# Fused GroupNorm and windowed attention in raw Bass: when the projection may reuse its PSUM accumulators in the last block

A Trainium2 kernel in raw Bass, reviewed for correctness before it was run.

## The reference

~~~python
import numpy as np
import jax
import jax.numpy as jnp
def _softmax(x, axis=-1):
    return jax.nn.softmax(x, axis=axis)
def _gelu(x):
    return jax.nn.gelu(x, approximate=True)
def _silu(x):
    return jax.nn.silu(x)
def _sigmoid(x):
    return jax.nn.sigmoid(x)
def _layernorm(x, axis=-1, eps=1e-05):
    m = jnp.mean(x, axis=axis, keepdims=True)
    v = jnp.var(x, axis=axis, keepdims=True)
    return (x - m) / jnp.sqrt(v + eps)
def _scatter_add(tgt, idx, src, axis=0):
    return tgt.at[idx].add(src)
def _segment_sum(src, seg, n):
    return jax.ops.segment_sum(src, seg, n)
kernel_name = 'mk_conv_preact_d1_conv_nhwc384_r2_fe2ccc'
def setup_inputs(seed: int=0):
    np.random.seed(seed)
    _w = jnp.asarray
    def _rec_inputs():
        import jax
        import jax.numpy as jnp
        _gk = jax.random.key(seed)
        x = -0.0001204 + 0.9999 * jax.random.normal(jax.random.fold_in(_gk, 1), (8, 56, 88, 192), jnp.float32)
        return x
    x = _rec_inputs()
    def _L0_conv_setup():
        import jax, jax.numpy as jnp
        import numpy as np
        WH, WW = (7, 11)
        NUM_HEADS = 8
        key = jax.random.key(seed)
        ks = jax.random.split(key, 5)
        B, H, W, C = (8, 56, 88, 192)
        x = jax.random.normal(ks[0], (B, H, W, C), dtype=jnp.float32)
        s = 1.0 / np.sqrt(C)
        qkv_w = jax.random.normal(ks[1], (C, 3 * C), dtype=jnp.float32) * s
        qkv_b = jax.random.normal(ks[2], (3 * C,), dtype=jnp.float32) * 0.02
        proj_w = jax.random.normal(ks[3], (C, C), dtype=jnp.float32) * s
        proj_b = jax.random.normal(ks[4], (C,), dtype=jnp.float32) * 0.02
        return {'x': x, 'qkv_w': qkv_w, 'qkv_b': qkv_b, 'proj_w': proj_w, 'proj_b': proj_b}
    _L0_conv_all = _L0_conv_setup()
    _L0_conv_in = {k: v for k, v in _L0_conv_all.items() if k in ('qkv_w', 'qkv_b', 'proj_w', 'proj_b')}
    del _L0_conv_all
    return {'x': x, 'L0_conv_qkv_w': _L0_conv_in['qkv_w'], 'L0_conv_qkv_b': _L0_conv_in['qkv_b'], 'L0_conv_proj_w': _L0_conv_in['proj_w'], 'L0_conv_proj_b': _L0_conv_in['proj_b']}
def reference(x, L0_conv_qkv_w, L0_conv_qkv_b, L0_conv_proj_w, L0_conv_proj_b):
    import jax
    import jax.numpy as jnp
    def _L0_conv_ref(x, qkv_w, qkv_b, proj_w, proj_b):
        import jax, jax.numpy as jnp
        import numpy as np
        WH, WW = (7, 11)
        NUM_HEADS = 8
        B, H, W, C = x.shape
        Wh, Ww = (WH, WW)
        nh = NUM_HEADS
        hd = C // nh
        pad_h = (Wh - H % Wh) % Wh
        pad_w = (Ww - W % Ww) % Ww
        xp = jnp.pad(x, ((0, 0), (0, pad_h), (0, pad_w), (0, 0)))
        Hp, Wp = (xp.shape[1], xp.shape[2])
        nH, nW = (Hp // Wh, Wp // Ww)
        xw = xp.reshape(B, nH, Wh, nW, Ww, C).transpose(0, 1, 3, 2, 4, 5)
        Bnw = B * nH * nW
        N = Wh * Ww
        xw = xw.reshape(Bnw, N, C)
        qkv = xw @ qkv_w + qkv_b
        q, k, v = jnp.split(qkv, 3, axis=-1)
        q = q.reshape(Bnw, N, nh, hd).transpose(0, 2, 1, 3)
        k = k.reshape(Bnw, N, nh, hd).transpose(0, 2, 1, 3)
        v = v.reshape(Bnw, N, nh, hd).transpose(0, 2, 1, 3)
        attn = jnp.einsum('bhnd,bhmd->bhnm', q, k) / jnp.sqrt(jnp.float32(hd)).astype(q.dtype)
        attn = jax.nn.softmax(attn, axis=-1)
        out = jnp.einsum('bhnm,bhmd->bhnd', attn, v)
        out = out.transpose(0, 2, 1, 3).reshape(Bnw, N, C)
        out = out @ proj_w + proj_b
        out = out.reshape(B, nH, nW, Wh, Ww, C).transpose(0, 1, 3, 2, 4, 5).reshape(B, Hp, Wp, C)
        if pad_h or pad_w:
            out = out[:, :H, :W, :]
        return out
    def _gn(v, G=32, eps=1e-05):
        B_, H_, W_, C_ = v.shape
        g = v.reshape(B_, H_, W_, G, C_ // G)
        m = jnp.mean(g, axis=(1, 2, 4), keepdims=True)
        s = jnp.var(g, axis=(1, 2, 4), keepdims=True)
        return ((g - m) / jnp.sqrt(s + eps)).reshape(v.shape)
    def _ln_c(v, eps=1e-06):
        m = jnp.mean(v, axis=-1, keepdims=True)
        s = jnp.var(v, axis=-1, keepdims=True)
        return (v - m) / jnp.sqrt(s + eps)
    def _ln_t(v, eps=1e-05):
        m = jnp.mean(v, axis=-1, keepdims=True)
        s = jnp.var(v, axis=-1, keepdims=True)
        return (v - m) / jnp.sqrt(s + eps)
    def _to_tokens(v):
        B_, H_, W_, C_ = v.shape
        return v.reshape(B_, H_ * W_, C_)
    def _from_tokens(t, like):
        return t.reshape(like.shape)
    x = x + _L0_conv_ref(_gn(x), L0_conv_qkv_w, L0_conv_qkv_b, L0_conv_proj_w, L0_conv_proj_b)
    return x
_drawn_inputs = setup_inputs
def setup_inputs(seed=0):
    import zlib
    import numpy as np
    out = dict(_drawn_inputs(seed))
    spreads = {}
    factors = {'L0_conv_qkv_b': 2.72, 'L0_conv_proj_b': 2.989}
    for name, (base, spread) in spreads.items():
        noise = np.random.default_rng([zlib.crc32(name.encode()), seed]).standard_normal(out[name].shape)
        drawn = base * np.exp(spread * noise) if base else spread * noise
        out[name] = jnp.asarray(drawn.astype(out[name].dtype))
    for name, factor in factors.items():
        out[name] = (out[name] * factor).astype(out[name].dtype)
    return out
~~~

## The kernel before

This version failed with a data race:

~~~text
PsumBankConflict: PSUM bank conflict (core 0): PE WRITE(ps_b) and the earlier DVE READ(ps_b) both use PSUM bank 7, partitions 0-31, and nothing orders them: the earlier instruction is DVE instruction #2227 and engine PE is only synchronized with DVE instructions through #2226. Two engines may not access one 2048-byte PSUM bank within the same 32-partition quadrant at the same time, reads included and whether or not their bytes overlap (here partitions 0-111 on DVE and 0-111 on PE): the bank is one single-ported RAM per partition and the hardware does not arbitrate. On trn2 the NEFF runs to completion and NRT reports TRAINIUM_NC_ERROR_TYPE_PSUM_COLLISION (NRT_EXEC_COMPLETED_WITH_ERR, code 1004), a colliding read can return corrupted data and a colliding Activation or DVE write is mostly dropped; measured for every pairing of a PE write, an Activation read or write and a DVE read or write in one block, clean across quadrants and across banks. Order the two with a semaphore wait, or put them on different banks. (neuron-cc's scheduler fences such pairs, in a pass concourse does not run; Tile serializes the accesses to each PSUM bank.)
[cut]
~~~

~~~python
import math
from contextlib import ExitStack
import concourse.bass as bass
from concourse import mybir
F32 = mybir.dt.float32
F16 = mybir.dt.float16
BF16 = mybir.dt.bfloat16
ALU = mybir.AluOpType
ACT = mybir.ActivationFunctionType
AXIS = mybir.AxisListType
RMAX = bass.bass_isa.ReduceOp.max
BATCH, HEIGHT, WIDTH, CH = 8, 56, 88, 192
WIN_H, WIN_W = 7, 11
TOK = WIN_H * WIN_W
TOKE = TOK + 1
HEADS, HD = 8, 24
GROUPS, GCH = 32, 6
EPS = 1e-5
NWC = WIDTH // WIN_W
STRIPS = 2
ROWS = STRIPS * WIN_H
PART = ROWS * NWC
BLOCKS = BATCH * HEIGHT // ROWS
BLOCKS_IMG = HEIGHT // ROWS
WINS = STRIPS * NWC
PAIRS = WINS // 2
N_PAIRS = BLOCKS * PAIRS
PAIRS_IMG = BLOCKS_IMG * PAIRS
TILES = WIN_W
COLS = WINS * TOK
CA, CB = 128, CH - 128
ROW_G, NG, NJ = 32, 4, 2
AUG = HD + 1
FULL = 128
PAD = FULL - TOK
NUM = 4 * TOK
HALF = 2 * WIN_W
N_PART = HALF * GCH // 2
SAMPLES = 4 * PART
DEN_P, DEN_F = 44, 28
STEP_TILES = [(0, 2), (2, 2), (4, 2), (6, 1), (7, 1), (8, 1), (9, 1), (10, 1)]
PIECES = [(0, 4), (4, 3), (7, 2), (9, 2)]
STAT_PIECES = [(0, 6), (6, 5)]
X_LEAD = PAIRS + 2
SPLIT_LEAD = X_LEAD + 1
NORM_LEAD = SPLIT_LEAD + 1
AV_LAG = 1
NUM_LAG = 2
INV_LAG = 4
BACK_LAG = 5
O_LAG = 8
P_LAG = PAIRS + O_LAG
FIRST, END = -NORM_LEAD, N_PAIRS + P_LAG
V_BUFS, NUM_BUFS, DEN_BUFS, INV_BUFS, ROW_BUFS = 4, 8, 4, 4, 8
AUG_ONE = 32768.0
MARGIN = 4.0
BIAS_ROOM = 64.0
LOG_SHIFT = math.log(64.0)
A_HI, B_HI2, A_LO, B_LO1 = range(4)
STAT = 512 - 4 * GROUPS
HI2, LO, ONE = CH, CH + CB, 2 * CH + CB
def exists(index, limit=N_PAIRS):
    return 0 <= index < limit
def stat_groups(slot):
    out = []
    for g in range(1, BATCH):
        base = g * PAIRS_IMG
        for h, first in ((0, base - 53), (1, base - 37)):
            for n in range(GROUPS):
                at = first + n // 2
                if at < FIRST:
                    at = FIRST + (2 * (at - first) + n % 2) // 4
                if at == slot:
                    out.append((g, h, n))
    return out
M1, DEV, SQ, DEV2, M2, ROOT, NEWTON, RSTD = 21, 20, 19, 18, 17, 16, 15, 14
def image_at(slot, lead):
    g, r = divmod(slot + lead, PAIRS_IMG)
    return g if r == 0 and 1 <= g < BATCH else None
def window_attention(nc, x, qkv_w, qkv_b, proj_w, proj_b, out):
    x_rows = x.rearrange("b (s r) (w c) d -> (b s) (r w) (c d)", r=ROWS, c=WIN_W)
    x_blk = x.rearrange("b (s r) (w c) d -> (b s) w r (c d)", r=ROWS, c=WIN_W)
    out_blk = out.rearrange("b (s r) (w c) d -> (b s) w r (c d)", r=ROWS, c=WIN_W)
    den_dram = nc.dram_tensor("den_dram", (ROW_BUFS, NG, NUM), F32, kind="Internal").ap()
    with ExitStack() as ctx:
        def sb(name, shape, dt=F32):
            return ctx.enter_context(nc.sbuf_tensor(name, shape, dt))
        def sem(name):
            return ctx.enter_context(nc.semaphore(name))
        ident = sb("ident", [128, 128])
        ident16 = sb("ident16", [128, 128], F16)
        ident_aug = sb("ident_aug", [TOK, TOK], BF16)
        ones = sb("ones", [128, 128])
        wA, wB, wB_lo = sb("wA", [CA, 3 * CH]), sb("wB", [128, 3 * CH]), sb("wB_lo", [128, 3 * CH])
        bias_in, bias_lo = sb("bias_in", [128, 3 * CH]), sb("bias_lo", [128, 3 * CH])
        p32 = sb("p32", [128, NJ, CH])
        W = ("hiA", "loA", "B", "Bb")
        wqk = {k: sb(f"wqk_{k}", [128, 4, NG, ROW_G], F16) for k in W}
        wv = {k: sb(f"wv_{k}", [128, CH], F16) for k in W}
        wp_hi, wp_lo = sb("wp_hi", [128, NJ, CH], F16), sb("wp_lo", [128, NJ, CH], F16)
        bp, bp_hi, bp_lo = sb("bp", [128, CH]), sb("bp_hi", [1, CH], F16), sb("bp_lo", [1, CH], F16)
        big_parts, big_own, big = sb("big_parts", [128, 4, 3]), sb("big_own", [128, 4]), sb("big", [128, 4])
        big_inv, bp_big, scale_inv = sb("big_inv", [128, 4]), sb("bp_big", [128, 1]), sb("scale_inv", [128, 1])
        exp_scale, out_scale, exp_shift = sb("exp_scale", [128, 1]), sb("out_scale", [128, 1]), sb("exp_shift", [128, 1])
        x_stat = [sb(f"x_stat{h}", [PART, HALF, CH]) for h in range(2)]
        stat6 = [sb(f"stat6_{p}", [PART, 2, GROUPS, 6]) for p in range(2)]
        mean_all, rstd_all = sb("mean_all", [PART, BATCH * GROUPS]), sb("rstd_all", [PART, BATCH * GROUPS])
        st_sum, st_var, half_power = sb("st_sum", [PART, GROUPS]), sb("st_var", [PART, GROUPS]), sb("half_power", [PART, GROUPS])
        st_root, newton = sb("st_root", [PART, GROUPS]), sb("newton", [PART, GROUPS])
        st_dev, st_sq = sb("st_dev", [PART, 2, GROUPS, 2]), sb("st_sq", [PART, 2, GROUPS, 2])
        x_norm = [sb(f"x_norm{p}", [PART, TILES, CH]) for p in range(2)]
        x_split = [sb(f"x_split{p}", [PART, TILES, 4 * CA], F16) for p in range(2)]
        y_blk = [sb(f"y_blk{p}", [PART, TILES, CH]) for p in range(2)]
        xT = [sb(f"xT{p}", [128, 4, COLS + PAD], F16) for p in range(2)]
        oT_hi = [sb(f"oT_hi{p}", [128, NJ, TILES, PART], F16) for p in range(2)]
        oT_lo = [sb(f"oT_lo{p}", [128, NJ, TILES, PART], F16) for p in range(2)]
        def sb_qk(name):
            return sb(name, [128, 4 * TOKE + PAD], F16)
        q_hi, q_lo = sb_qk("q_hi"), sb_qk("q_lo")
        k_hi = [sb_qk(f"k_hi{p}") for p in range(2)]
        k_lo = [sb_qk(f"k_lo{p}") for p in range(2)]
        v_all = [sb(f"v_all{p}", [TOK, 2 * HEADS, ROW_G]) for p in range(V_BUFS)]
        neg_max = sb("neg_max", [TOK, 4, NG, ROW_G], BF16)
        probs = [sb(f"probs{p}", [TOK, NG, 4 * TOK]) for p in range(2)]
        num = [sb(f"num{p}", [128, NUM]) for p in range(NUM_BUFS)]
        den = [sb(f"den{p}", [DEN_P, DEN_F]) for p in range(DEN_BUFS)]
        inv = [sb(f"inv{p}", [DEN_P, DEN_F]) for p in range(DEN_BUFS)]
        inv_all = [sb(f"inv_all{p}", [128, NUM]) for p in range(INV_BUFS)]
        o32 = [sb(f"o32_{p}", [128, NUM]) for p in range(2)]
        ps_s = ctx.enter_context(nc.psum_tensor("ps_s", [128, NG, 512], F32))
        ps_q = ctx.enter_context(nc.psum_tensor("ps_q", [128, 512], F32))
        ps_k = ctx.enter_context(nc.psum_tensor("ps_k", [128, 512], F32))
        ps_a = ctx.enter_context(nc.psum_tensor("ps_a", [128, 512], F32))
        ps_b = ctx.enter_context(nc.psum_tensor("ps_b", [128, 512], F32))
        ps_k16 = ps_k[:, :].bitcast(F16)
        pe_scores, pe_scoresT, pe_max = sem("pe_scores"), sem("pe_scoresT"), sem("pe_max_added")
        pe_q, pe_k, pe_v = sem("pe_q"), sem("pe_k"), sem("pe_v")
        pe_av, pe_proj, pe_xT = sem("pe_av"), sem("pe_proj"), sem("pe_xT")
        act_k, act_exp, act_xT, act_v = sem("act_k"), sem("act_exp"), sem("act_xT"), sem("act_v")
        act_num, act_oT, act_x = sem("act_num"), sem("act_oT"), sem("act_x")
        dve_max, dve_q_hi, dve_q, dve_k = sem("dve_max"), sem("dve_q_hi"), sem("dve_q"), sem("dve_k")
        dve_inv, dve_out = sem("dve_inv"), sem("dve_out")
        pool_o, pool_oT, pool_x = sem("pool_o"), sem("pool_oT"), sem("pool_x")
        dve_centred0, dve_norm0, pool_dup = sem("dve_centred0"), sem("dve_norm0"), sem("pool_dup")
        pool_centred, pool_norm = sem("pool_centred"), sem("pool_norm")
        dma_den = [sem(f"dma_den{p}") for p in range(DEN_BUFS)]
        dma_inv = [sem(f"dma_inv{p}") for p in range(DEN_BUFS)]
        dma_inv_all = [sem(f"dma_inv_all{p}") for p in range(INV_BUFS)]
        dma_x = [[sem(f"dma_x{p}_{k}") for k in range(len(PIECES))] for p in range(2)]
        dma_y = [[sem(f"dma_y{p}_{k}") for k in range(len(PIECES))] for p in range(2)]
        dma_out = [[sem(f"dma_out{p}_{k}") for k in range(len(PIECES))] for p in range(2)]
        dma_stat = [sem(f"dma_stat{p}") for p in range(2)]
        dma_w, dma_rows, dma_bias = sem("dma_w"), sem("dma_rows"), sem("dma_bias")
        pool_const, setup_w, weights_big = sem("pool_const"), sem("setup_w"), sem("weights_big")
        setup_chain, stat_read, stat_dev = sem("setup_chain"), sem("stat_read"), sem("stat_dev")
        pe_mean, pe_var, stat_var, pool_root = sem("pe_mean"), sem("pe_var"), sem("stat_var"), sem("pool_root")
        stats_done = sem("stats_done")
        def reach(eng, semaphore, count):
            if count > 0:
                eng.wait_ge(semaphore, count)
        def parity(s):
            return (s // PAIRS) % 2
        def piece(buf, k):
            t0, n = PIECES[k]
            return buf[:, t0:t0 + n, :].rearrange("p c d -> p (c d)")
        def piece_of(rows, c, k):
            t0, n = PIECES[k]
            return rows[c, :, :, t0 * CH:(t0 + n) * CH]
        def stat_landed(g):
            return 16 * (2 * min(g + 1, 2) + 4 * max(g - 1, 0))
        def x_step(bufs, s):
            t0, n = STEP_TILES[s % PAIRS]
            return bufs[parity(s)][:, t0:t0 + n, :]
        def xT_tokens(buf, c):
            return xT[buf][:, :, 0:COLS].rearrange("p k (v c r) -> p k v c r", v=WINS, c=WIN_W)[:, :, :, c, :]
        def xT_psum(c):
            at = 4 * c * PART
            return ps_k16[:, at:at + 4 * PART].rearrange("p (k v r) -> p k v r", k=4, v=WINS)
        def oT_tokens(t, s):
            at = (s % PAIRS) * 2 * WIN_H
            return t[parity(s)][:, :, :, at:at + 2 * WIN_H].rearrange("p j c t -> p (j c) t")
        def y_bank(r):
            return ps_q if r >= N_PAIRS - PAIRS and r % 2 else ps_b
        def by_column(t):
            return t[:, 0:NUM].rearrange("p (a t) -> p a t", t=2 * WIN_H)
        def scores():
            return ps_s[0:TOK, :, 0:4 * TOKE].rearrange("p g (a n) -> p g a n", a=4)[:, :, :, 0:TOK]
        def heads(t):
            return t[:, 0:4 * TOKE].rearrange("p (a n) -> p a n", a=4)[:, :, 0:TOK]
        def of_image(table, g):
            return table[:, g * GROUPS:(g + 1) * GROUPS]
        block = ctx.enter_context(nc.Block())
        @block.sync
        def _(sp):
            sp.wait_ge(pool_const, 3)
            p_rows = proj_w.rearrange("(j g d) c -> g d j c", g=NG, d=HD)
            for g in range(NG):
                sp.dma_start(p32[ROW_G * g:ROW_G * g + HD, :, :], p_rows[g, :, :, :]).then_inc(dma_rows, 16)
            b_row = qkv_b.rearrange("(a c) -> a c", a=1)
            for row in (CB, CB + ROW_G):
                sp.dma_start(bias_in[row:row + 1, :], b_row).then_inc(dma_rows, 16)
            sp.wait_ge(setup_w, 1)
            sp.dma_start(wp_hi[HD:HD + 1, 0, :], bp_hi[:, :]).then_inc(dma_bias, 16)
            sp.dma_start(wp_hi[ROW_G + HD:ROW_G + HD + 1, 0, :], bp_lo[:, :]).then_inc(dma_bias, 16)
            for i in range(FIRST, END):
                p = i - NUM_LAG
                if exists(p):
                    sp.wait_ge(act_num, p + 1)
                    reach(sp, dve_inv, p - DEN_BUFS + 1)
                    sp.dma_start(den[p % DEN_BUFS][:, :], num[p % NUM_BUFS][HD:128:ROW_G, :]).then_inc(dma_den[p % DEN_BUFS], 16)
                d = i - INV_LAG
                if exists(d):
                    sp.wait_ge(dve_inv, d + 1)
                    reach(sp, pool_o, d - ROW_BUFS + 1)
                    sp.dma_start(den_dram[d % ROW_BUFS, :, :].rearrange("g (a e) -> (g a) e", e=DEN_F), inv[d % DEN_BUFS][:, :])\
                        .then_inc(dma_inv[d % DEN_BUFS], 16)
                b = i - BACK_LAG
                if exists(b):
                    sp.wait_ge(dma_inv[b % DEN_BUFS], 16 * (b // DEN_BUFS + 1))
                    reach(sp, pool_o, b - INV_BUFS + 1)
                    for g in range(NG):
                        sp.dma_start(inv_all[b % INV_BUFS][ROW_G * g:ROW_G * (g + 1), :],
                                     den_dram[b % ROW_BUFS, g:g + 1, :].broadcast_to([ROW_G, NUM]))\
                            .then_inc(dma_inv_all[b % INV_BUFS], 16)
                c, r = divmod(i - 5, PAIRS)
                if r % 2 == 0 and 0 <= c < BLOCKS:
                    k = r // 2
                    reach(sp, dma_out[c % 2][k], 16 * (c // 2))
                    sp.dma_start(piece(y_blk[c % 2], k), piece_of(x_blk, c, k)).then_inc(dma_y[c % 2][k], 16)
                for h in range(2):
                    g, r = divmod(i + 67 - 16 * h, PAIRS_IMG)
                    if r % 3 == 0 and r <= 9 and 2 <= g < BATCH:
                        n, k = divmod(r // 3, 2)
                        t0, tiles = STAT_PIECES[k]
                        sp.wait_ge(stat_read, 2 * g + h - 1)
                        sp.dma_start(x_stat[h][:, n * TILES + t0:n * TILES + t0 + tiles, :].rearrange("p c d -> p (c d)"),
                                     x_rows[g * BLOCKS_IMG + 2 * h + n, :, t0 * CH:(t0 + tiles) * CH]).then_inc(dma_stat[h], 16)
            for p in range(2):
                for k in range(len(PIECES)):
                    sp.wait_ge(dma_out[p][k], 16 * (BLOCKS // 2))
        @block.gpsimd
        def _(pool):
            nc.gpsimd.memset(p32[:, :, :], 0.0).then_inc(pool_const, 1)
            nc.gpsimd.memset(bias_in[:, :], 0.0).then_inc(pool_const, 1)
            nc.gpsimd.memset(ident[:, :], 0.0).then_inc(pool_const, 1)
            nc.gpsimd.memset(ones[:, :], 1.0).then_inc(pool_const, 1)
            nc.gpsimd.memset(half_power[:, :], -0.5).then_inc(pool_const, 1)
            pool.wait_ge(pool_const, 5)
            nc.gpsimd.affine_select(out=ident[:, :], in_=ident[:, :], compare_op=ALU.not_equal, fill=1.0,
                                    base=0, pattern=[[-1, 128]], channel_multiplier=1).then_inc(pool_const, 1)
            for p in range(2):
                nc.gpsimd.memset(x_split[p][:, :, ONE:], 1.0)
            pool.wait_ge(weights_big, 1)
            nc.gpsimd.partition_all_reduce(big[:, :], big_own[:, :], 128, RMAX).then_inc(weights_big, 1)
            def root(g):
                pool.wait_ge(stat_var, g + 1)
                nc.gpsimd.tensor_tensor(st_root[:, :], st_var[:, :], half_power[:, :], ALU.pow).then_inc(pool_root, 1)
            root(0)
            def of_group(table, g, n):
                return of_image(table, g).unsqueeze(1).unsqueeze(3).broadcast_to([PART, n, GROUPS, GCH])
            for i in range(FIRST, END):
                o = i - O_LAG
                if exists(o):
                    pool.wait_ge(dma_inv_all[o % INV_BUFS], NG * 16 * (o // INV_BUFS + 1))
                    nc.gpsimd.tensor_tensor(o32[o % 2][:, :], num[o % NUM_BUFS][:, :], inv_all[o % INV_BUFS][:, :], ALU.mult)\
                        .then_inc(pool_o, 1)
                n = i + NORM_LEAD
                if exists(n) and n >= PAIRS:
                    g = n // PAIRS_IMG
                    if n % PAIRS_IMG == 0 or n == PAIRS:
                        pool.wait_ge(stats_done, g + 1)
                    if n % 2 == 0:
                        pool.wait_ge(dma_x[parity(n)][n % PAIRS // 2], 16 * (n // PAIRS // 2 + 1))
                    tiles = STEP_TILES[n % PAIRS][1]
                    x4 = x_step(x_norm, n).rearrange("p c (g k) -> p c g k", k=GCH)
                    nc.gpsimd.tensor_tensor(x4, x4, of_group(mean_all, g, tiles), ALU.subtract).then_inc(pool_centred, 1)
                    pool.wait_ge(pool_centred, n - PAIRS + 1)
                    nc.gpsimd.tensor_tensor(x4, x4, of_group(rstd_all, g, tiles), ALU.mult).then_inc(pool_norm, 1)
                x_s = i + SPLIT_LEAD
                if exists(x_s):
                    pool.wait_ge(act_x, x_s + 1)
                    xs = x_step(x_split, x_s)
                    nc.gpsimd.tensor_copy(xs[:, :, HI2:LO], xs[:, :, CA:CH])
                    nc.gpsimd.tensor_tensor(xs[:, :, LO:ONE], x_step(x_norm, x_s), xs[:, :, 0:CH], ALU.subtract)\
                        .then_inc(pool_x, 1)
                if exists(o):
                    pool.wait_ge(act_oT, o + 1)
                    nc.gpsimd.tensor_tensor(oT_tokens(oT_lo, o), by_column(o32[o % 2]), oT_tokens(oT_hi, o),
                                            ALU.subtract).then_inc(pool_oT, 1)
                g = image_at(i, ROOT)
                if g is not None:
                    root(g)
        @block.scalar
        def _(act):
            nc.scalar.dma_start(wA[:, :], qkv_w[0:CA, :]).then_inc(dma_w, 16)
            nc.scalar.dma_start(wB[0:CB, :], qkv_w[CA:CH, :]).then_inc(dma_w, 16)
            nc.scalar.dma_start(wB[CB:128, :], qkv_w[CA:CH, :]).then_inc(dma_w, 16)
            nc.scalar.dma_start(bp[:, :], proj_b.rearrange("(a c) -> a c", a=1).broadcast_to([128, CH])).then_inc(dma_w, 16)
            def load_half(g, h):
                reach(act, stat_read, 2 * g + h - 1)
                for n in range(2):
                    nc.scalar.dma_start(x_stat[h][:, n * TILES:(n + 1) * TILES, :].rearrange("p c d -> p (c d)"),
                                        x_rows[g * BLOCKS_IMG + 2 * h + n, :, :], max_dma_last_dim=2112)\
                        .then_inc(dma_stat[h], 16)
            def load_x(c, k):
                reach(act, pool_x, PAIRS * (c - 2) + 2 * k + 2)
                nc.scalar.dma_start(piece(x_norm[c % 2], k), piece_of(x_blk, c, k)).then_inc(dma_x[c % 2][k], 16)
            def store_y(c, k):
                act.wait_ge(dve_out, PAIRS * c + 2 * k + 2)
                nc.scalar.dma_start(piece_of(out_blk, c, k), piece(y_blk[c % 2], k)).then_inc(dma_out[c % 2][k], 16)
            for h in range(2):
                load_half(0, h)
            for c in range(2):
                for k in range(len(PIECES)):
                    load_x(c, k)
            load_half(1, 0)
            load_half(1, 1)
            for i in range(FIRST, END):
                p = i - NUM_LAG
                if exists(p):
                    act.wait_ge(pe_av, p + 1)
                    reach(act, pool_o, p - NUM_BUFS + 1)
                    nc.scalar.activation(num[p % NUM_BUFS][:, :], ps_a[:, 0:NUM], ACT.Copy).then_inc(act_num, 1)
                x_s = i - 1 + X_LEAD
                if exists(x_s):
                    act.wait_ge(pe_xT, x_s + 1)
                    t0, n = STEP_TILES[x_s % PAIRS]
                    for c in range(n):
                        last = nc.scalar.activation(xT_tokens(parity(x_s), t0 + c), xT_psum(c), ACT.Copy)
                    last.then_inc(act_xT, 1)
                x_s = i + SPLIT_LEAD
                if exists(x_s):
                    if x_s < PAIRS:
                        act.wait_ge(dve_norm0, 1)
                    else:
                        act.wait_ge(pool_norm, x_s - PAIRS + 1)
                    nc.scalar.activation(x_step(x_split, x_s)[:, :, 0:CH], x_step(x_norm, x_s), ACT.Copy)\
                        .then_inc(act_x, 1)
                v = i + 1
                if exists(v):
                    act.wait_ge(pe_v, v + 1)
                    nc.scalar.activation(v_all[v % V_BUFS][:, :, 0:HD],
                                         ps_a[0:TOK, 0:2 * CH].rearrange("p (h d) -> p h d", d=HD), ACT.Copy)\
                        .then_inc(act_v, 1)
                k = i + 1
                if exists(k):
                    act.wait_ge(pe_k, k + 1)
                    nc.scalar.activation(heads(k_hi[k % 2]), heads(ps_k), ACT.Copy).then_inc(act_k, 1)
                o = i - O_LAG
                if exists(o):
                    act.wait_ge(pool_o, o + 1)
                    reach(act, pe_proj, o // PAIRS * PAIRS - PAIRS)
                    nc.scalar.activation(oT_tokens(oT_hi, o), by_column(o32[o % 2]), ACT.Copy).then_inc(act_oT, 1)
                if exists(i):
                    act.wait_ge(pe_scoresT, i + 1)
                    reach(act, pe_av, i - 1)
                    nc.scalar.activation(probs[i % 2][:, :, :].rearrange("p g (a n) -> p g a n", a=4), scores(),
                                         ACT.Exp, bias=exp_shift[0:TOK, :], scale=exp_scale[0:TOK, :])\
                        .then_inc(act_exp, 1)
                c, r = divmod(i + 18, PAIRS)
                if r % 2 == 0 and 2 <= c < BLOCKS:
                    load_x(c, r // 2)
                c, r = divmod(i - P_LAG - 2, PAIRS)
                if r % 2 == 0 and 0 <= c < BLOCKS:
                    store_y(c, r // 2)
            store_y(BLOCKS - 1, 3)
        @block.vector
        def _(dve):
            chained = [0]
            def link(instruction):
                chained[0] += 1
                instruction.then_inc(setup_chain, 1)
                dve.wait_ge(setup_chain, chained[0])
            tt, ts, copy = nc.vector.tensor_tensor, nc.vector.tensor_scalar, nc.vector.tensor_copy
            memset = nc.vector.memset
            def group_stats(g, h, n):
                if n == 0:
                    dve.wait_ge(dma_stat[h], stat_landed(g))
                last = nc.vector.bn_stats(stat6[g % 2][:, h, n, :], x_stat[h][:, :, GCH * n:GCH * (n + 1)])
                if n == GROUPS - 1:
                    last.then_inc(stat_read, 1)
            def parts(g):
                return stat6[g % 2][:, :, :, :].rearrange("p h g (e t) -> p h g e t", e=2)
            def mean(g):
                dve.wait_ge(pe_mean, g + 1)
                sums = ps_q[0:PART, STAT:STAT + 4 * GROUPS].rearrange("p (h g e) -> p g h e", h=2, e=2)
                link(nc.vector.tensor_reduce(st_sum[:, :], sums, AXIS.XY, ALU.add))
                link(ts(of_image(mean_all, g), st_sum[:, :], 1.0 / SAMPLES, None, ALU.mult))
            def deviations(g):
                for h in range(2):
                    last = tt(st_dev[:, h, :, :], parts(g)[:, h, :, :, 1],
                              of_image(mean_all, g).unsqueeze(2).broadcast_to([PART, GROUPS, 2]), ALU.subtract)
                link(last)
            def square(g):
                link(tt(st_sq[:, :, :, :], st_dev[:, :, :, :], st_dev[:, :, :, :], ALU.mult))
            def second_moments(g):
                for h in range(2):
                    last = nc.vector.scalar_tensor_tensor(out=st_dev[:, h, :, :], in0=st_sq[:, h, :, :], scalar=float(N_PART),
                                                          in1=parts(g)[:, h, :, :, 2], op0=ALU.mult, op1=ALU.add)
                last.then_inc(stat_dev, 1)
            def variance(g):
                dve.wait_ge(pe_var, g + 1)
                sums = ps_q[0:PART, STAT:STAT + 4 * GROUPS].rearrange("p (h g e) -> p g h e", h=2, e=2)
                link(nc.vector.tensor_reduce(st_sum[:, :], sums, AXIS.XY, ALU.add))
                ts(st_var[:, :], st_sum[:, :], 1.0 / (SAMPLES * N_PART), EPS, ALU.mult, ALU.add).then_inc(stat_var, 1)
            def newton_step(g):
                dve.wait_ge(pool_root, g + 1)
                dve.wait_ge(stat_var, g + 1)
                link(tt(newton[:, :], st_root[:, :], st_root[:, :], ALU.mult))
                link(tt(newton[:, :], newton[:, :], st_var[:, :], ALU.mult))
            def newton_root(g):
                link(ts(newton[:, :], newton[:, :], -0.5, 1.5, ALU.mult, ALU.add))
                tt(of_image(rstd_all, g), st_root[:, :], newton[:, :], ALU.mult).then_inc(stats_done, 1)
            memset(exp_shift[:, :], LOG_SHIFT)
            memset(neg_max[:, :, :, :], 0.0)
            for p in range(V_BUFS):
                memset(v_all[p][:, :, HD + 1:], 0.0)
                memset(v_all[p][:, :, HD:HD + 1], 1.0)
            for k in W:
                memset(wqk[k][:, :, :, :], 0.0)
            for t in (q_hi, q_lo, *k_hi, *k_lo):
                memset(t[:, :], 0.0)
            for p in range(2):
                memset(xT[p][:, :, COLS:], 0.0)
            link(memset(big_parts[:, :, :], 0.0))
            def magnitude(kind, n, t):
                return nc.vector.tensor_reduce(big_parts[:, kind, n:n + 1], t, AXIS.X, ALU.max, apply_absolute_value=True)
            dve.wait_ge(dma_w, 4 * 16)
            dve.wait_ge(dma_rows, 6 * 16)
            for kind in range(3):
                cols = slice(kind * CH, (kind + 1) * CH)
                magnitude(kind, 0, wA[:, cols])
                magnitude(kind, 1, wB[:, cols])
                last = magnitude(kind, 2, bias_in[:, cols])
            magnitude(3, 0, p32[:, :, :].rearrange("p j c -> p (j c)"))
            last = nc.vector.tensor_reduce(bp_big[:, :], bp[:, :], AXIS.X, ALU.max, apply_absolute_value=True)
            link(last)
            link(ts(big_parts[:, 0:3, 2:3], big_parts[:, 0:3, 2:3], 1.0 / BIAS_ROOM, None, ALU.mult))
            link(nc.vector.tensor_reduce(big_own[:, :], big_parts[:, :, :], AXIS.X, ALU.max))
            link(ts(big_own[:, :], big_own[:, :], 1e-30, None, ALU.max))
            ts(big_own[:, 0:2], big_own[:, 0:2], MARGIN, None, ALU.mult).then_inc(weights_big, 1)
            for h in range(2):
                for n in range(GROUPS):
                    group_stats(0, h, n)
            mean(0)
            deviations(0)
            square(0)
            second_moments(0)
            variance(0)
            newton_step(0)
            newton_root(0)
            for k in range(len(PIECES)):
                dve.wait_ge(dma_x[0][k], 16)
            dve.wait_ge(stats_done, 1)
            x4 = x_norm[0][:, :, :].rearrange("p c (g k) -> p c g k", k=GCH)
            def of_group(table):
                return of_image(table, 0).unsqueeze(1).unsqueeze(3).broadcast_to([PART, TILES, GROUPS, GCH])
            tt(x4, x4, of_group(mean_all), ALU.subtract).then_inc(dve_centred0, 1)
            dve.wait_ge(dve_centred0, 1)
            tt(x4, x4, of_group(rstd_all), ALU.mult).then_inc(dve_norm0, 1)
            dve.wait_ge(weights_big, 2)
            link(nc.vector.reciprocal(scale_inv[:, :], big[:, 2:3]))
            link(ts(bp_big[:, :], bp_big[:, :], 1.0 / BIAS_ROOM, None, ALU.mult))
            link(tt(bp_big[:, :], bp_big[:, :], scale_inv[:, :], ALU.mult))
            link(tt(big[:, 3:4], big[:, 3:4], bp_big[:, :], ALU.max))
            link(tt(out_scale[:, :], big[:, 2:3], big[:, 3:4], ALU.mult))
            link(nc.vector.reciprocal(scale_inv[:, :], out_scale[:, :]))
            link(ts(bp[:, :], bp[:, :], scale_inv[:, :], None, ALU.mult))
            link(copy(bp_hi[:, :], bp[0:1, :]))
            link(tt(bp_lo[:, :], bp[0:1, :], bp_hi[:, :], ALU.subtract))
            link(nc.vector.reciprocal(big_inv[:, :], big[:, :]))
            link(tt(exp_scale[:, :], big[:, 0:1], big[:, 1:2], ALU.mult))
            link(ts(exp_scale[:, :], exp_scale[:, :], float(HD) ** -0.5, None, ALU.mult))
            for kind in range(3):
                cols = slice(kind * CH, (kind + 1) * CH)
                for w in (wA, wB, bias_in):
                    last = ts(w[:, cols], w[:, cols], big_inv[:, kind:kind + 1], None, ALU.mult)
            link(ts(p32[:, :, :], p32[:, :, :], big_inv[:, 3:4], None, ALU.mult))
            def spread(t, rows=slice(0, 128)):
                return t[rows, :, :, :].rearrange("p a g e -> p (a g) e")[:, :, 0:HD]
            def by_head(w, rows=slice(0, 128)):
                return w[rows, 0:2 * CH].rearrange("p (h d) -> p h d", d=HD)
            top, low, r64, r96 = slice(0, CB), slice(CB, 128), slice(CB, CB + ROW_G), slice(CB + ROW_G, 128)
            v = slice(2 * CH, 3 * CH)
            copy(spread(wqk["hiA"]), by_head(wA))
            copy(wv["hiA"][:, :], wA[:, v])
            copy(spread(wqk["Bb"]), by_head(wB))
            copy(wv["Bb"][:, :], wB[:, v])
            copy(wp_hi[:, :, :], p32[:, :, :])
            copy(spread(wqk["B"], top), by_head(wB, top))
            link(copy(wv["B"][top, :], wB[top, v]))
            tt(spread(wqk["loA"]), by_head(wA), spread(wqk["hiA"]), ALU.subtract)
            tt(wv["loA"][:, :], wA[:, v], wv["hiA"][:, :], ALU.subtract)
            tt(wp_lo[:, :, :], p32[:, :, :], wp_hi[:, :, :], ALU.subtract).then_inc(setup_w, 1)
            tt(spread(wqk["B"], low), by_head(wB, low), spread(wqk["Bb"], low), ALU.subtract)
            link(tt(wv["B"][low, :], wB[low, v], wv["Bb"][low, :], ALU.subtract))
            copy(spread(wqk["Bb"], low), by_head(bias_in, low))
            link(copy(wv["Bb"][low, :], bias_in[low, v]))
            tt(bias_lo[r96, 0:2 * CH].rearrange("p (h d) -> p h d", d=HD), by_head(bias_in, r96), spread(wqk["Bb"], r96), ALU.subtract)
            link(tt(bias_lo[r96, v], bias_in[r96, v], wv["Bb"][r96, :], ALU.subtract))
            copy(spread(wqk["Bb"], r96), by_head(bias_lo, r96))
            copy(wv["Bb"][r96, :], bias_lo[r96, v])
            link(memset(wqk["Bb"][CB:CB + 1, 2:4, :, HD:HD + 1], AUG_ONE))
            dve.wait_ge(pool_const, 6)
            copy(ident16[:, :], ident[:, :])
            ts(ident_aug[:, :], ident[0:TOK, 0:TOK], 1.0 / AUG_ONE, None, ALU.mult).then_inc(setup_w, 1)
            for i in range(FIRST, END):
                if exists(i):
                    dve.wait_ge(pe_scores, i + 1)
                    nc.vector.tensor_reduce(neg_max[:, :, :, HD:HD + 1].rearrange("p a g e -> p g (a e)"),
                                            scores(), AXIS.X, ALU.max, negate=True).then_inc(dve_max, 1)
                r = i - P_LAG
                if exists(r):
                    dve.wait_ge(pe_proj, r + 1)
                    if r % 2 == 0:
                        dve.wait_ge(dma_y[parity(r)][r % PAIRS // 2], 16 * (r // PAIRS // 2 + 1))
                    y = x_step(y_blk, r)
                    nc.vector.scalar_tensor_tensor(
                        out=y, in0=y_bank(r)[0:PART, 0:STEP_TILES[r % PAIRS][1] * CH].rearrange("p (c d) -> p c d", d=CH),
                        scalar=out_scale[0:PART, :], in1=y, op0=ALU.mult, op1=ALU.add).then_inc(dve_out, 1)
                if exists(i):
                    dve.wait_ge(pe_max, i + 1)
                    tt(heads(q_lo), heads(ps_q), heads(q_hi), ALU.subtract).then_inc(dve_q, 1)
                k = i + 1
                if exists(k):
                    dve.wait_ge(act_k, k + 1)
                    tt(heads(k_lo[k % 2]), heads(ps_k), heads(k_hi[k % 2]), ALU.subtract).then_inc(dve_k, 1)
                d = i - INV_LAG
                if exists(d):
                    dve.wait_ge(dma_den[d % DEN_BUFS], 16 * (d // DEN_BUFS + 1))
                    reach(dve, dma_inv[d % DEN_BUFS], 16 * (d // DEN_BUFS))
                    nc.vector.reciprocal(inv[d % DEN_BUFS][:, :], den[d % DEN_BUFS][:, :]).then_inc(dve_inv, 1)
                for job in stat_groups(i):
                    group_stats(*job)
                q = i + 1
                if exists(q):
                    dve.wait_ge(pe_q, q + 1)
                    copy(heads(q_hi), heads(ps_q)).then_inc(dve_q_hi, 1)
                if image_at(i, M1) is not None:
                    mean(image_at(i, M1))
                if image_at(i, DEV) is not None:
                    deviations(image_at(i, DEV))
                if image_at(i, SQ) is not None:
                    square(image_at(i, SQ))
                if image_at(i, DEV2) is not None:
                    second_moments(image_at(i, DEV2))
                if image_at(i, M2) is not None:
                    variance(image_at(i, M2))
                if image_at(i, NEWTON) is not None:
                    newton_step(image_at(i, NEWTON))
                if image_at(i, RSTD) is not None:
                    newton_root(image_at(i, RSTD))
        @block.tensor
        def _(pe):
            mm = nc.tensor.matmul
            def means(g, begins=False):
                pe.wait_ge(stat_read, 2 * g + 2)
                rhs = stat6[g % 2][:, :, :, :].rearrange("p h g (e t) -> p (h g e) t", e=2)[:, :, 1]
                mm(ps_q[0:PART, STAT:STAT + 4 * GROUPS], ones[0:PART, 0:PART], rhs, start=begins, stop=True, skip_group_check=True).then_inc(pe_mean, 1)
            def squares(g, begins=False):
                pe.wait_ge(stat_dev, g + 1)
                mm(ps_q[0:PART, STAT:STAT + 4 * GROUPS], ones[0:PART, 0:PART], st_dev[:, :, :, :].rearrange("p h g e -> p (h g e)"),
                   start=begins, stop=True, skip_group_check=True).then_inc(pe_var, 1)
            pe.wait_ge(pool_const, 6)
            means(0, True)
            squares(0, True)
            pe.wait_ge(setup_w, 2)
            pe.wait_ge(dma_bias, 2 * 16)
            reach(pe, stat_var, 1)
            def products(dst, pairs, first=True):
                for n, (lhsT, rhs) in enumerate(pairs):
                    last = mm(dst, lhsT, rhs, start=first and n == 0, stop=n == len(pairs) - 1, skip_group_check=True)
                return last
            PASSES = ((A_HI, "hiA"), (A_HI, "loA"), (A_LO, "hiA"), (B_HI2, "B"), (B_LO1, "Bb"))
            def qk_projection(bank, which, j, s):
                at = 2 * (s % PAIRS) * TOK
                dst = bank[:, 2 * j * TOKE:2 * (j + 1) * TOKE].rearrange("p (w n) -> p w n", w=2)[:, :, 0:TOK]
                return products(dst, [(wqk[w][:, 2 * which + j, :, :].rearrange("p g e -> p (g e)"),
                                       xT[parity(s)][:, c, at:at + 2 * TOK]) for c, w in PASSES], first=j == 0)
            def v_projection(s):
                for w in range(2):
                    at = (2 * (s % PAIRS) + w) * TOK
                    last = products(ps_a[:, w * CH:(w + 1) * CH],
                                    [(xT[parity(s)][:, c, at:at + FULL], wv[k][:, :]) for c, k in PASSES], first=w == 0)
                return last
            def project(bank, r, c):
                t0 = STEP_TILES[r % PAIRS][0]
                hi, lo = oT_hi[parity(r)], oT_lo[parity(r)]
                passes = []
                for j in range(NJ):
                    passes += [(hi[:, j, t0 + c, :], wp_hi[:, j, :]), (hi[:, j, t0 + c, :], wp_lo[:, j, :]),
                               (lo[:, j, t0 + c, :], wp_hi[:, j, :])]
                return products(bank[0:PART, c * CH:(c + 1) * CH], passes, first=c == 0)
            def attention_output(s, w):
                for j in range(NJ):
                    for g in range(NG):
                        at = (2 * w + j) * TOK
                        o = ps_a[ROW_G * g:ROW_G * (g + 1), 2 * j * TOK:2 * (j + 1) * TOK]\
                            .rearrange("p (c w r) -> p c w r", c=WIN_W, w=2)[:, :, w, :]
                        last = mm(o, v_all[s % V_BUFS][:, HEADS * w + NG * j + g, :], probs[s % 2][:, g, at:at + TOK],
                                  start=True, stop=True, skip_group_check=True)
                return last
            def rows(g):
                return slice(ROW_G * g, ROW_G * g + AUG)
            def transposed_scores(s, pairs, begins):
                for k, q in pairs:
                    for w in range(2):
                        for j in range(NJ):
                            a, at = (2 * j + w) * TOKE, (2 * w + j) * TOKE
                            for g in range(NG):
                                last = mm(ps_s[:, g, at:at + TOK], k[rows(g), a:a + FULL], q[rows(g), a:a + TOK],
                                          start=begins, stop=False, skip_group_check=True)
                            begins = False
                return last
            for i in range(FIRST, END):
                if exists(i):
                    pe.wait_ge(dve_q_hi, i + 1)
                    pe.wait_ge(act_k, i + 1)
                    reach(pe, act_exp, i)
                    for w in range(2):
                        for j in range(NJ):
                            a, at = (2 * j + w) * TOKE, (2 * w + j) * TOKE
                            for g in range(NG):
                                last = mm(ps_s[:, g, at:at + TOK], q_hi[rows(g), a:a + FULL],
                                          k_hi[i % 2][rows(g), a:a + TOK], start=w == 0 and j == 0, stop=True,
                                          skip_group_check=True)
                    last.then_inc(pe_scores, 1)
                r = i - P_LAG
                if exists(r):
                    reach(pe, dve_out, r if r < N_PAIRS - PAIRS else r - 1)
                    if r == N_PAIRS - PAIRS + 1:
                        pe.wait_ge(dve_q, N_PAIRS)
                    if r % PAIRS == 0:
                        pe.wait_ge(pool_oT, r + PAIRS)
                    for c in range(STEP_TILES[r % PAIRS][1]):
                        last = project(y_bank(r), r, c)
                    last.then_inc(pe_proj, 1)
                v = i + 1
                if exists(v):
                    reach(pe, act_xT, min(v // PAIRS * PAIRS + PAIRS, N_PAIRS))
                    reach(pe, act_num, i - NUM_LAG + 1)
                    reach(pe, act_v, v)
                    v_projection(v).then_inc(pe_v, 1)
                k = i + 1
                if exists(k):
                    pe.wait_ge(act_xT, min(i + X_LEAD, N_PAIRS))
                    reach(pe, dve_k, k)
                    qk_projection(ps_k, 1, 0, k)
                    qk_projection(ps_k, 1, 1, k).then_inc(pe_k, 1)
                if exists(i):
                    pe.wait_ge(dve_max, i + 1)
                    for w in range(2):
                        for j in range(NJ):
                            at = (2 * j + w) * TOKE
                            last = mm(ps_q[:, at:at + TOK], neg_max[:, 2 * w + j, :, :].rearrange("p g e -> p (g e)"),
                                      ident_aug[:, :], start=False, stop=True, skip_group_check=True)
                    last.then_inc(pe_max, 1)
                    pe.wait_ge(dve_k, i + 1)
                    transposed_scores(i, ((k_hi[i % 2], q_hi), (k_lo[i % 2], q_hi)), True)
                if exists(i):
                    pe.wait_ge(dve_q, i + 1)
                    transposed_scores(i, ((k_hi[i % 2], q_lo),), False).then_inc(pe_scoresT, 1)
                q = i + 1
                if exists(q):
                    reach(pe, dve_q, q)
                    qk_projection(ps_q, 0, 0, q)
                    if image_at(i, M1) is not None:
                        means(image_at(i, M1))
                    if image_at(i, M2) is not None:
                        squares(image_at(i, M2))
                    qk_projection(ps_q, 0, 1, q).then_inc(pe_q, 1)
                x_s = i + X_LEAD
                if exists(x_s):
                    reach(pe, dve_k, i + 2)
                    reach(pe, act_xT, x_s)
                    pe.wait_ge(pool_x, x_s + 1)
                    t0, n = STEP_TILES[x_s % PAIRS]
                    for c in range(n):
                        for chunk in range(4):
                            at = (4 * c + chunk) * PART
                            last = nc.tensor.transpose(ps_k16[:, at:at + PART],
                                                       x_split[parity(x_s)][:, t0 + c, chunk * CA:(chunk + 1) * CA],
                                                       ident16[0:PART, 0:PART])
                    last.then_inc(pe_xT, 1)
                a = i - AV_LAG
                if exists(a):
                    pe.wait_ge(act_exp, a + 1)
                    pe.wait_ge(act_v, min(i + 2, N_PAIRS))
                    reach(pe, act_num, a)
                    attention_output(a, 0)
                    attention_output(a, 1).then_inc(pe_av, 1)
def kernel(x, L0_conv_qkv_w, L0_conv_qkv_b, L0_conv_proj_w, L0_conv_proj_b):
    import numpy as np
    import concourse.bacc as bacc
    from concourse.bass_utils import run_bass_kernel_spmd
    nc = bacc.Bacc("TRN2", target_bir_lowering=False, num_devices=1)
    given = {"x": x, "qkv_w": L0_conv_qkv_w, "qkv_b": L0_conv_qkv_b, "proj_w": L0_conv_proj_w, "proj_b": L0_conv_proj_b}
    arrays = {f"in_{name}": np.ascontiguousarray(a) for name, a in given.items()}
    args = [nc.dram_tensor(name, a.shape, mybir.dt.from_np(a.dtype), kind="ExternalInput").ap()
            for name, a in arrays.items()]
    out = nc.dram_tensor("out", (BATCH, HEIGHT, WIDTH, CH), F32, kind="ExternalOutput").ap()
    window_attention(nc, *args, out)
    result = run_bass_kernel_spmd(nc, [arrays], core_ids=[0])
    return result.results[0]["out"]
~~~

## The change

The kernel normalises each image by groups, runs 7×11 window attention with fp16 hi/lo operand pairs, projects the result and adds the residual, software-pipelined over 256 window pairs. Output projections use bank `ps_b`. In the last block they alternate between `ps_b` and the by then idle `ps_q`, so that the tensor engine can run one step ahead of the vector engine's evacuation. The change sets the step from which the relaxed wait on `dve_out` applies, so that the first step of the last block still waits for the preceding evacuation.

~~~diff
--- before.py
+++ after.py
@@ -626,9 +626,9 @@
                                           skip_group_check=True)
                     last.then_inc(pe_scores, 1)
                 r = i - P_LAG
                 if exists(r):
-                    reach(pe, dve_out, r if r < N_PAIRS - PAIRS else r - 1)
+                    reach(pe, dve_out, r if r <= N_PAIRS - PAIRS else r - 1)
                     if r == N_PAIRS - PAIRS + 1:
                         pe.wait_ge(dve_q, N_PAIRS)
                     if r % PAIRS == 0:
                         pe.wait_ge(pool_oT, r + PAIRS)
~~~

## The check

The check is the build for the chip, then a run in the instruction-level simulator with its race detector on. The run must end, and the outputs must be finite and agree with the reference within bounds. The ways it can end:

A. it passes
B. a data race: two accesses to the same memory (SBUF, PSUM or DRAM) that nothing orders, a PSUM bank conflict among them
C. a semaphore race: a wait that different increments can meet, or an increment or clear that is not ordered with a wait and can change what the wait sees
D. deadlock or hang: instructions wait on each other for ever, whether the build finds the cycle, the simulator stops, or the run times out
E. NaN or inf turns up in an output or on the way
F. wrong values: finite, but they differ from the reference by more than the check allows
G. a read of memory that was never written or still holds another tile's data, or an access out of bounds
H. the build refuses the kernel: no space, an operand or instruction that the hardware rules do not allow, or a check of the builder such as low-precision accumulation
I. the chip stops the program with an error

## The review, before the run

Constants: `N_PAIRS` = 256, `PAIRS` = 8, `P_LAG` = 16, so the last block is r = 248..255. Step r runs at i = r + 16, and the loop ends at i = 271.

**Projection banks against evacuation (highest risk).** `y_bank(r)` returns `ps_q` only for odd r ≥ 248. The bank sequence is therefore 247 → `ps_b`, 248 → `ps_b`, 249 → `ps_q`, 250 → `ps_b`, 251 → `ps_q`, up to 255 → `ps_q`. DVE increments `dve_out` once per r, so a count of n means reads 0..n-1 are complete.
- Old code, r = 248: waited for 247, which covers reads through 246. The read of `ps_b` for 247 was still open. From i = 260 DVE runs only the output step, so reads 246 and 247 are adjacent instructions. This matches #2226 and #2227 in the report.
- New code, r = 248: waits for 248, which covers 247. Closed.
- r = 249 waits for 248 and writes `ps_q`, while read 248 may still be on `ps_b`. Different banks, safe.
- r = 250 waits for 249, which covers 248, the last `ps_b` reader.
- r = 251 waits for 250, which covers 249, the last `ps_q` reader. 252..255 repeat this.

**First projection use of `ps_q`.** Earlier DVE readers are the `q_hi` copy, the `q_lo` subtraction and the statistics reductions. The last is the `q_lo` subtraction at i = 255. `pe.wait_ge(dve_q, N_PAIRS)` at r = 249 covers it and everything before it on DVE. ACT never reads `ps_q`, and PE writes no queries after i = 254 and no max rows after i = 255.

**Accumulation bits.** `project` starts with `first=c == 0`. Per the Trainium skill's PSUM page, that clears the bits of the whole bank over the written quadrants, so the c = 1 group overwrites its columns first and then accumulates. At most 2 × 192 = 384 fp32 columns are used, within 512. Old query or statistics contents of `ps_q` cannot leak in.

**Deadlock.** The wait at r = 248 needs DVE step 247. That step needs `pe_proj` 248, issued by the preceding PE step, and its `dma_y` piece, whose load was issued by i = 259. There is no cycle; this is the wait every r < 248 already uses.

**Read after write.** DVE waits for `pe_proj` r + 1 and picks the bank with the same `y_bank(r)`. The two sides agree.

**Output tail.** `store_y` in the loop reaches block 31, k = 2 at i = 270. The trailing `store_y(BLOCKS - 1, 3)` waits for 256. SP then waits for 16 × 16 on each `dma_out`, which is 16 blocks per parity. Complete.

**oT buffers.** r = 248 waits for `pool_oT` 256. No later pair rewrites that parity.

**Statistics.** 448 partial means of 66 elements give 29568 = 56·88·6. M2 + 66·dev² is divided by 448·66, then eps, pow and a Newton step. For images 1 to 7, sums land in columns 384..511 with `start=False`, after the q projection's start cleared the bits. Consistent.

**Attention numerics.** The augmented row carries −max/32768 in `q_lo` against 32768 in `k_hi`, the same shift for every key of a query. The rounded max therefore cancels in the softmax. Denominators come from the ones column of `v_all`, and the projection bias rides on that normalised row in two fp16 parts. Scales are undone by `exp_scale` and `out_scale`.

**Other semaphores.** `dma_den`, `dma_inv` and `dma_inv_all` have one semaphore per slot and wait for full generation counts. The steady-state hazards are untouched, and the reported conflict sits near the end of the run, after those paths had been exercised.

The place deserving least trust is the alternating tail, r = 248..255, above all the 248/249 boundary. The enumeration closes it. The residual doubt is numerical, because the earlier run stopped before comparing outputs.

Chances: A 90%, B 4%, C 1%, D 1%, E 0.5%, F 2.5%, G 0.5%, H 0.3%, I 0.2%.

Forecast: A

## The result

The version passed the check. It also gave the right result on a Trainium2 chip.

## Why

**The projection banks decide it.** The earlier run names a PE write and a DVE read of `ps_b`, bank 7, with PE synchronised only through the DVE instruction just before the reader. Only `project` writes `ps_b`, and only the output step of DVE reads it. Each of those reads increments `dve_out`, so waiting for n covers reads 0 to n-1.

`N_PAIRS` is 256 and `PAIRS` is 8. `y_bank` sends only odd r from 249 on to `ps_q`, so steps 247 and 248 both use `ps_b`.
- Before the change, step 248 took the branch `r - 1` and waited for 247. Read 247 was left open.
- Earlier steps waited for r, and steps 249 to 255 alternate banks. Step 248 is therefore the only step the old line left open.
- From trip 260 DVE runs only the output step, so reads 246 and 247 are consecutive instructions. That fits #2226 and #2227: counting the DVE program from 1 without its waits gives 2235 instructions, so read 247, eight before the last, is #2227.

The new line is `reach(pe, dve_out, r if r <= N_PAIRS - PAIRS else r - 1)`. Step 248 now waits for 248, which includes read 247. Later steps need only the previous reader of their own bank: step 250 waits for 249 and so covers read 248, and step 251 waits for 250 and so covers read 249. The two versions differ in this one comparison; the first raced and the second passed.

Putting the cutoff one step later would also be safe by the same count, at the price of some overlap. A further relaxation to `r - 2` would leave read 248 open when step 250 writes `ps_b`. Neither was run.

**First projection into `ps_q`.** The last DVE read of `ps_q` before that projection is the `q_lo` subtraction of trip 255. The line `pe.wait_ge(dve_q, N_PAIRS)` at step 249 covers it. PE had already waited for the same count in trip 255, through `pe.wait_ge(dve_q, i + 1)` before the `q_lo` scores. The later line repeats an ordering that exists; removing it was not run.

**Statistics in `ps_q`.** For images 1 to 7, DVE reads columns 384 to 511 in `mean` and `variance` after the `q_hi` copy. PE next writes that bank with the max rows of the following trip, behind `pe.wait_ge(dve_max, i + 1)`. The instruction that satisfies this wait stands after the statistics reads in DVE order. Dropping the statistics reads below the next maximum would remove that order.

**Sharing of `ps_a`.** The value projection waits for `act_num` up to `i - NUM_LAG + 1`, so the attention output of the previous trip has been copied out. The attention output waits for `act_v` up to `min(i + 2, N_PAIRS)`, so the values of pair i+1 have left the bank. A count one lower in the first wait would let PE write under an ACT read. In the second it would do so from trip 246 on; up to trip 245 the line `reach(pe, dve_k, i + 2)` before the transposes also covers that copy, since ACT copies the values before `k_hi`.

**Accumulation.** `project` starts only with `c == 0`. As the Trainium skill's PSUM page describes, that start clears the bank's written-bits in the quadrants it writes, so the second tile's first product overwrites its own columns. Starting each tile anew would do no harm to a finished first tile; starting inside a tile's six passes would lose partial sums.

**Not settled.** The passing run shows that values lie within the bounds, not by how much. No run shows what the extra wait costs, or whether the old version would have given wrong data on a chip.

## On a chip

This version also gave the right result on a Trainium2 chip, so nothing stays open for that run. In general a simulator pass leaves real timing untested: the Trainium skill's PSUM page says colliding accesses are not arbitrated, and that near the edge of the overlap a read can be wrong even without the error being raised. The bank order itself rests on the waits in the code, not on timing.

## The review in hindsight

The forecast was right, and the deciding step was the list of banks against `dve_out` counts: "New code, r = 248: waits for 248, which covers 247. Closed." Carrying the list on through 251 showed that the relaxed wait is valid once the banks alternate.

Two steps were right but could be tighter. The deadlock paragraph says step 247 needs "its `dma_y` piece, whose load was issued by i = 259". DVE waits on `dma_y` only for even r; the piece that serves step 247 was waited for at 246, and its load stands at trip 251. So 259 is a true bound, though a late one, and the conclusion is unaffected.

The review also credits the `dve_q` wait at step 249 with ordering the first use of `ps_q`. PE had already waited for 256 in trip 255, which the line before the `q_lo` scores shows.

## What to carry to other kernels

When an accumulator changes from one bank to two in mid-run, write out the bank of every step across the switch, and for each write find the last access to that same bank by another engine, earlier users of the new bank included. A wait relaxed by one leaves the preceding step's read open, so check at every step where it applies that the preceding step used another bank; the first such step can come one step after the switch begins. PSUM order must be checked by bank and quadrant, reads included, since hardware does not arbitrate.
